# A change to a kernel

A Trainium2 kernel in Tile. Each change is traced through the code before it is run; then its result is given, and at the end why.

## The inputs

From the reference program:

~~~python
kernel_name = 'mk_conv_attn_hybrid_d4_conv_nchw256_0988f4'
~~~

The reference program's inputs, by name, type and shape:

~~~text
x: float32 [2, 256, 32, 32]
L0_conv_ln1_w: float32 [256]
L0_conv_ln1_b: float32 [256]
L0_conv_ln2_w: float32 [256]
L0_conv_ln2_b: float32 [256]
L0_conv_m1_in_w: float32 [256, 1024]
L0_conv_m1_in_b: float32 [1024]
L0_conv_m1_conv_w: float32 [512, 1, 4]
L0_conv_m1_conv_b: float32 [512]
L0_conv_m1_xproj_w: float32 [512, 48]
L0_conv_m1_dt_w: float32 [16, 512]
L0_conv_m1_dt_b: float32 [512]
L0_conv_m1_A_log: float32 [512, 16]
L0_conv_m1_D: float32 [512]
L0_conv_m1_out_w: float32 [512, 256]
L0_conv_m1_out_b: float32 [256]
L0_conv_m2_in_w: float32 [256, 1024]
L0_conv_m2_in_b: float32 [1024]
L0_conv_m2_conv_w: float32 [512, 1, 4]
L0_conv_m2_conv_b: float32 [512]
L0_conv_m2_xproj_w: float32 [512, 48]
L0_conv_m2_dt_w: float32 [16, 512]
L0_conv_m2_dt_b: float32 [512]
L0_conv_m2_A_log: float32 [512, 16]
L0_conv_m2_D: float32 [512]
L0_conv_m2_out_w: float32 [512, 256]
L0_conv_m2_out_b: float32 [256]
L1_conv_w1: float32 [128, 256, 7, 7]
L1_conv_b1: float32 [128]
L1_conv_w2: float32 [49, 128, 1, 1]
L1_conv_b2: float32 [49]
L2_attn_Wq: float32 [256, 256]
L2_attn_Wk: float32 [256, 256]
L2_attn_Wv: float32 [256, 256]
L2_attn_Wm: float32 [256, 256]
L2_attn_W1: float32 [512, 512]
L2_attn_W2: float32 [512, 256]
L2_attn_g1: float32 [256]
L2_attn_b1: float32 [256]
L2_attn_g2: float32 [256]
L2_attn_b2: float32 [256]
L2_ffn_gate_w: float32 [256, 16]
L2_ffn_gate_b: float32 [16]
L2_ffn_w1: float32 [16, 256, 512]
L2_ffn_w2: float32 [16, 256, 512]
L2_ffn_w3: float32 [16, 512, 256]
L3_attn_Wq: float32 [256, 256]
L3_attn_bq: float32 [256]
L3_attn_Wk: float32 [256, 256]
L3_attn_bk: float32 [256]
L3_attn_Wv: float32 [256, 256]
L3_attn_bv: float32 [256]
L3_ffn_gate_w: float32 [256, 16]
L3_ffn_gate_b: float32 [16]
L3_ffn_w1: float32 [16, 256, 512]
L3_ffn_w2: float32 [16, 256, 512]
L3_ffn_w3: float32 [16, 512, 256]
~~~

## The kernel

This version passes the check below. Parts that the changes do not touch are left out, as marked.

~~~python
from contextlib import ExitStack
from itertools import chain, islice
import concourse.bass as bass
import concourse.tile as tile
from concourse import mybir
from concourse.ap import dram_disjoint_views
from concourse.masks import make_identity
from concourse._compat import with_exitstack
F32 = mybir.dt.float32
I32 = mybir.dt.int32
BF16 = mybir.dt.bfloat16
AF = mybir.ActivationFunctionType
# ... lines 13 to 16 left out
P = 128
NB = 2
HW = 1024
W = 32
# ... lines 21 to 23 left out
NT = T // P
TC = 512
NCH = T // TC
TPC = TC // P
DI = 512
NDC = DI // P
# ... lines 30 to 32 left out
NTAP = 49
# ... lines 34 to 57 left out
class Net:
    def __init__(self, ctx, tc, cols, rows):
        self.tc, self.nc = tc, tc.nc
        nc = self.nc
        const = ctx.enter_context(tc.tile_pool(name="const", bufs=1))
# ... lines 63 to 72 left out
        self.one = const.tile([P, 1], F32, name="one")
# ... lines 74 to 83 left out
    def counters(self, const):
# ... lines 85 to 103 left out
        place = const.tile([P, 2 * NT], F32, name="place_of")
        for out, pattern, base, by in (
# ... lines 106 to 108 left out
            (place, [[P, 2 * NT]], -2 * T, 0),
# ... lines 110 to 117 left out
        nc.vector.tensor_copy(self.place16, place)
# ... lines 119 to 129 left out
    def rstd(self, out, var):
        self.nc.scalar.activation(out, var, AF.Sqrt, bias=self.eps5)
        self.nc.vector.reciprocal(out, out)
    def norm_rows(self, outs, ins, by=None):
        nc, n = self.nc, len(ins)
        mv = self.small.tile([P, n, 2], F32, tag="ln_mv", name="ln_mv")
        for i, a in enumerate(ins):
            st = self.small.tile([P, 6], F32, tag="ln_st", name="ln_st")
            nc.vector.bn_stats(out=st, in_=a)
            nc.vector.bn_aggr(out=mv[:, i, :], in_=st)
        rs = self.small.tile([P, n], F32, tag="ln_rs", name="ln_rs")
        self.rstd(rs, mv[:, :, 1])
        if by is nc.scalar:
            off = self.small.tile([P, n], F32, tag="ln_off", name="ln_off")
            nc.vector.scalar_tensor_tensor(off, mv[:, :, 0], -1.0, rs, ALU.mult, ALU.mult)
            for i, (o, a) in enumerate(zip(outs, ins)):
                nc.scalar.activation(
                    o, a, AF.Identity, scale=rs[:, i : i + 1], bias=off[:, i : i + 1]
                )
            return
        for i, (o, a) in enumerate(zip(outs, ins)):
            nc.vector.tensor_scalar(o, a, mv[:, i, 0:1], rs[:, i : i + 1], ALU.subtract, ALU.mult)
    def transposed(self, pool, tiles, cc, tag):
        ps = pool.tile([P, TC], F32, tag=tag, name=f"{tag}_t")
        for i, a in enumerate(tiles):
            self.nc.tensor.transpose(
                ps[:, i * P : (i + 1) * P], a[:, cc * P : (cc + 1) * P], self.ident
            )
        return ps
class GroupNorm:
    def __init__(self, net, pool, psum, x):
        self.net, self.pool, self.psum, self.x = net, pool, psum, x
        nc = net.nc
        self.grp = pool.tile([P, P], F32, name="gn_grp")
        nc.vector.memset(self.grp, 0.125)
        g3 = self.grp.rearrange("p (g j) -> p g j", j=8)
        nc.gpsimd.affine_select(
            out=g3, in_=g3, compare_op=ALU.is_ge, fill=0.0, base=0,
            pattern=[[-8, 16], [0, 8]], channel_multiplier=1,
        )
        nc.gpsimd.affine_select(
            out=g3, in_=g3, compare_op=ALU.is_ge, fill=0.0, base=7,
            pattern=[[8, 16], [0, 8]], channel_multiplier=-1,
        )
    def image(self, b):
        net, nc, pool, x = self.net, self.net.nc, self.pool, self.x
        n = NCC
        mv = pool.tile([P, n, 2], F32, name=f"gn_mv{b}")
        for cc in range(NCC):
            st = net.small.tile([P, 2, 6], F32, tag="gn_st", name=f"gn_st{b}{cc}")
            for h in range(2):
                nc.vector.bn_stats(out=st[:, h, :], in_=x[:, cc, b, h * 512 : (h + 1) * 512])
            nc.vector.bn_aggr(out=mv[:, cc, :], in_=st.rearrange("p h s -> p (h s)"))
        ps = self.psum.tile([P, TC], F32, tag="ht", name=f"gn_ps{b}")
        nc.tensor.matmul(ps[:, :n], lhsT=self.grp, rhs=mv[:, :, 0], start=True, stop=True)
        gm = pool.tile([P, n], F32, name=f"gn_gm{b}")
        nc.vector.tensor_copy(gm, ps[:, :n])
        d = pool.tile([P, n], F32, name=f"gn_d{b}")
        nc.vector.tensor_sub(d, mv[:, :, 0], gm)
        nc.vector.tensor_mul(d, d, d)
        nc.vector.tensor_add(d, d, mv[:, :, 1])
        ps = self.psum.tile([P, TC], F32, tag="ht", name=f"gn_ps2{b}")
        nc.tensor.matmul(ps[:, :n], lhsT=self.grp, rhs=d, start=True, stop=True)
        rs = pool.tile([P, n], F32, name=f"gn_rs{b}")
        net.rstd(rs, ps[:, :n])
        for h in range(2):
            for cc in range(NCC):
                xh = x[:, cc, b, h * TC : (h + 1) * TC]
                nc.vector.tensor_scalar(
# ... lines 199 to 206 stand in the diff
        self.wpool, self.one, self.two, self.scanp, self.dram, self.ps_mm, self.ps_da, self.ps_ht = pools
# ... lines 208 to 213 stand in the diff
        self.in_sb = wpool.tile([P, NCC, DI], F32, tag="in_w", name=f"{m}_in_sb")
        nc.sync.dma_start(self.in_sb, in_w[:, :, :DI])
        self.xp_sb = wpool.tile([P, NDC, XD], F32, tag="xproj_w", name=f"{m}_xp_sb")
        nc.sync.dma_start(self.xp_sb, xproj_w)
        self.dt_sb = wpool.tile([RANK, DI], F32, tag="dt_w", name=f"{m}_dt_sb")
        nc.sync.dma_start(self.dt_sb, dt_w)
        self.aneg = wpool.tile([P, NDC * NS], F32, tag="aneg", name=f"{m}_aneg", bufs=2)
        nc.scalar.activation(self.aneg, net.col(f"{m}_A_log", 0, NDC * NS), AF.Exp)
        nc.vector.tensor_scalar_mul(self.aneg, self.aneg, -1.0)
        self.state = wpool.tile([P, NS, NDC], F32, tag="state", name=f"{m}_state", bufs=2)
    def diagonals(self):
        self.taps = self.wpool.tile(
            [P, NDC * 4, P], F32, tag="taps", name=f"{self.m}_taps"
        )
        for i in range(NDC * 4):
            self.net.nc.gpsimd.tensor_scalar_mul(
                self.taps[:, i, :], self.net.ident, self.net.col(f"{self.m}_conv_w", i)
            )
            yield
    def load_rest(self):
        net, nc, m, wpool = self.net, self.net.nc, self.m, self.wpool
        in_w, out_w, xproj_w, dt_w = self.weights
        self.gate_sb = wpool.tile([P, NCC, DI], F32, tag="gate_w", name=f"{m}_gate_sb")
        nc.sync.dma_start(self.gate_sb, in_w[:, :, DI:])
        yield
        self.out_sb = wpool.tile([P, NDC, C], F32, tag="out_w", name=f"{m}_out_sb")
        nc.sync.dma_start(self.out_sb, out_w)
        self.skip = wpool.tile([P, NDC, P], F32, tag="skip", name=f"{m}_skip")
        for dc in range(NDC):
            nc.gpsimd.tensor_scalar_mul(self.skip[:, dc, :], net.ident, net.col(f"{m}_D", dc))
        yield
    @staticmethod
    def first(j):
        return j % (HW // TC) == 0
    def front(self, j, alone=False):
        net, nc, m, one, two = self.net, self.net.nc, self.m, self.one, self.two
# ... lines 250 to 256 stand in the diff
            nc.gpsimd.tensor_copy(pre[:, :, 0:3], self.carry)
        for mc in range(NDC):
            ps = self.ps_mm.tile([P, TC], F32, tag="mm", name=f"{m}_in_{j}_{mc}")
            for kc in range(NCC):
                nc.tensor.matmul(
                    ps, lhsT=self.in_sb[:, kc, mc * P : (mc + 1) * P], rhs=self.xt[:, kc, tok],
                    start=(kc == 0), stop=(kc == NCC - 1),
# ... lines 264 to 269 stand in the diff
            )
            nc.gpsimd.tensor_copy(self.carry, pre[:, :, TC : TC + 3])
        for dc in range(NDC):
            b = net.col(f"{m}_conv_b", dc)
            if alone and dc % 2:
                nc.vector.tensor_scalar(
                    xs[:, dc, :], pre[:, dc, 0:TC], net.col(f"{m}_conv_w", dc * 4), b,
                    ALU.mult, ALU.add,
                )
                for k in range(1, 4):
                    nc.vector.scalar_tensor_tensor(
                        xs[:, dc, :], pre[:, dc, k : k + TC],
                        net.col(f"{m}_conv_w", dc * 4 + k), xs[:, dc, :], ALU.mult, ALU.add,
                    )
                nc.scalar.activation(xs[:, dc, :], xs[:, dc, :], AF.Silu)
                continue
            ps = self.ps_mm.tile([P, TC], F32, tag="mm", name=f"{m}_conv_{j}_{dc}")
            for k in range(4):
                nc.tensor.matmul(
                    ps, lhsT=self.taps[:, dc * 4 + k, :], rhs=pre[:, dc, k : k + TC],
                    start=(k == 0), stop=(k == 3),
                )
                if k == 1:
                    yield
            nc.scalar.activation(xs[:, dc, :], ps, AF.Silu if alone else AF.Identity, bias=b)
            yield
        if not alone:
            nc.scalar.activation(xs, xs, AF.Silu)
            yield
        xd = two.tile([XD, TC], F32, tag="xd", name=f"{m}_xd_{j}")
        ps = self.ps_mm.tile([P, TC], F32, tag="mm", name=f"{m}_xd_ps_{j}")
        for dc in range(NDC):
            nc.tensor.matmul(
                ps[:XD, :], lhsT=self.xp_sb[:, dc, :], rhs=xs[:, dc, :],
                start=(dc == 0), stop=(dc == NDC - 1),
            )
            if dc == 1:
                yield
        nc.scalar.copy(xd, ps[:XD, :])
        bd = self.dram.tile([NS, TC], F32, tag="bd", name=f"{m}_bd_{j}")
        nc.scalar.dma_start(bd, xd[RANK : RANK + NS, :])
        yield
        ct = two.tile([P, TPC, NS], F32, tag="ct", name=f"{m}_ct_{j}")
        ps = self.ps_mm.tile([P, TC], F32, tag="mm", name=f"{m}_ct_ps_{j}")
        for i in range(TPC):
            nc.tensor.transpose(
                ps[:, i * XD : (i + 1) * XD], xd[:, i * P : (i + 1) * P], net.ident[:XD, :XD]
            )
        nc.scalar.copy(
            ct, ps[:, : TPC * XD].rearrange("p (i k) -> p i k", k=XD)[:, :, RANK + NS :]
        )
# ... lines 321 to 327 stand in the diff
            ps = pool.tile([P, TC], F32, tag=tag, name=f"{m}_dt_{j}_{dc}")
            nc.tensor.matmul(
                ps, lhsT=self.dt_sb[:, dc * P : (dc + 1) * P], rhs=xd[:RANK, :],
                start=True, stop=True,
            )
            b = net.col(f"{m}_dt_b", dc)
            nc.scalar.activation(e[:, dc, :], ps, AF.Abs, bias=b)
            if alone:
                nc.vector.tensor_scalar(delta[:, dc, :], ps, b, 0.0, ALU.add, ALU.max)
            else:
                nc.scalar.activation(delta[:, dc, :], ps, AF.Relu, bias=b)
            yield
        parts = [slice(dc, dc + 1) for dc in range(NDC)] if alone else [slice(0, NDC)]
        for a in parts:
            nc.scalar.activation(e[:, a, :], e[:, a, :], AF.Exp, scale=-1.0)
        yield
        for a in parts:
            nc.scalar.activation(ln[:, a, :], e[:, a, :], AF.Ln, bias=net.one)
        yield
        for dc in range(NDC):
            w = du[:, dc, :]
            if alone:
                nc.vector.tensor_scalar(w, e[:, dc, :], 1.0, -1.0, ALU.add, ALU.add)
            else:
                nc.scalar.activation(w, e[:, dc, :], AF.Identity, bias=net.one)
                nc.scalar.activation(w, w, AF.Identity, bias=net.minus_one)
            eng.tensor_sub(w, e[:, dc, :], w)
            yield
            eng.tensor_add(ln[:, dc, :], ln[:, dc, :], w)
            yield
            eng.tensor_add(delta[:, dc, :], delta[:, dc, :], ln[:, dc, :])
            yield
# ... lines 360 to 366 stand in the diff
        ya = self.two.tile([P, TPC, DI], F32, tag="ya", name=f"{m}_ya_{j}")
        yb = self.one.tile([P, TPC, DI], F32, tag="yb", name=f"{m}_yb_{j}")
        self.chunks[j] = xs, ya, yb
        G = 2
        half = [P, G, TC]
        def keep(n, hs):
            for g, h in enumerate(hs):
                nc.scalar.copy(state[:, n, g * G : (g + 1) * G], h[:, :, TC - 1])
        def rest(n, hs):
            for i in range(TPC):
                ps = self.ps_ht.tile([P, DI], F32, tag="ht", name=f"{m}_ht_{j}_{n}_{i}")
                for dc in range(NDC):
                    nc.tensor.transpose(
                        ps[:, dc * P : (dc + 1) * P], hs[dc // G][:, dc % G, i * P : (i + 1) * P],
                        net.ident,
# ... lines 382 to 389 stand in the diff
                    )
# ... lines 391 to 396 stand in the diff
            for g in range(NDC // G):
                h = scanp.tile(half, F32, tag="h", name=f"{m}_h_{j}_{n}_{g}", bufs=6)
                made = (nc.vector if start and n == 0 else nc.gpsimd).tensor_mul(
                    h, du[:, g * G : (g + 1) * G, :], b.unsqueeze(1).to_broadcast(half)
                )
                hs.append(h)
            self.product = made
            for dc in range(NDC):
                da = self.ps_da.tile([P, TC], F32, tag="da", name=f"{m}_da_{j}_{n}_{dc}")
                i = dc * NS + n
                nc.scalar.activation(
                    da, delta[:, dc, :], AF.Exp, scale=self.aneg[:, i : i + 1]
                )
                h = hs[dc // G][:, dc % G, :]
                nc.vector.tensor_tensor_scan(
                    h, da, h, 0.0 if first else state[:, n, dc : dc + 1], ALU.mult, ALU.add
                )
                next(before, None)
                if n or dc:
                    next(between, None)
            before = chain(before, rest(n, hs))
        for _ in between:
            pass
        return before
    def back(self, j, last=False):
        net, nc, m, xt = self.net, self.net.nc, self.m, self.xt
        y, *sums = self.chunks.pop(j)
        tok = slice(j * TC, (j + 1) * TC)
        gate = self.one.tile([P, NDC, TC], F32, tag="gate", name=f"{m}_gate_{j}")
        for dc in range(NDC):
            ps = self.ps_mm.tile([P, TC], F32, tag="mm", name=f"{m}_g_{j}_{dc}")
            for kc in range(NCC):
                nc.tensor.matmul(
                    ps, lhsT=self.gate_sb[:, kc, dc * P : (dc + 1) * P], rhs=xt[:, kc, tok],
                    start=(kc == 0), stop=(kc == NCC - 1),
                )
            nc.scalar.activation(
                gate[:, dc, :], ps, AF.Identity, bias=net.col(f"{m}_in_b", NDC + dc)
            )
            yield
        nc.scalar.activation(gate, gate, AF.Silu)
        yield
        if last:
            for cc in range(NCC):
                x = self.one.tile([P, TC], F32, tag="r", name=f"{m}_x_{j}_{cc}", bufs=3)
                at = j % (HW // TC) * TC
                nc.sync.dma_start(x, self.x[j // (HW // TC), cc, :, at : at + TC])
                nc.gpsimd.tensor_scalar_add(x, x, net.col(f"{m}_ln_b", cc))
                nc.gpsimd.tensor_add(xt[:, cc, tok], xt[:, cc, tok], x)
                yield
        for dc in range(NDC):
            ps = self.ps_mm.tile([P, TC], F32, tag="mm", name=f"{m}_y_{j}_{dc}")
            nc.tensor.matmul(
                ps, lhsT=self.skip[:, dc, :], rhs=y[:, dc, :], start=True, stop=False
            )
            for k, ya in enumerate(sums):
                for i in range(TPC):
                    nc.tensor.matmul(
# ... lines 455 to 462 stand in the diff
            if i % 2 == 0:
                ps = self.ps_mm.tile([P, TC], F32, tag="mm", name=f"{m}_out_{j}_{i}")
            a = ps[:, i % 2 * C : (i % 2 + 1) * C]
            nc.tensor.matmul(
                a, lhsT=net.ones_row, rhs=self.out_b, start=True, stop=False
            )
            for dc in range(NDC):
                nc.tensor.matmul(
                    a, lhsT=y[:, dc, i * P : (i + 1) * P], rhs=self.out_sb[:, dc, :],
                    start=False, stop=(dc == NDC - 1),
                )
            found.append(a)
            yield
        tiles = [o[:, i, :] for i in range(TPC)]
        net.norm_rows(tiles, found, nc.scalar)
        yield
        for cc in range(NCC):
            ps = net.transposed(self.ps_mm, tiles, cc, "mm")
            if last:
                nc.vector.scalar_tensor_tensor(
                    xt[:, cc, tok], ps, net.col(f"{m}_ln_w", cc), xt[:, cc, tok],
                    ALU.mult, ALU.add,
                )
                yield
                continue
            r = self.one.tile([P, TC], F32, tag="r", name=f"{m}_r_{j}_{cc}", bufs=3)
            nc.scalar.activation(
                r, ps, AF.Identity, scale=net.col(f"{m}_ln_w", cc), bias=net.col(f"{m}_ln_b", cc)
            )
            nc.gpsimd.tensor_add(xt[:, cc, tok], xt[:, cc, tok], r)
            if self.x is not None:
                x = self.one.tile([P, TC], F32, tag="r", name=f"{m}_x_{j}_{cc}", bufs=3)
                at = j % (HW // TC) * TC
                nc.sync.dma_start(x, self.x[j // (HW // TC), cc, :, at : at + TC])
                nc.gpsimd.tensor_add(xt[:, cc, tok], xt[:, cc, tok], x)
            yield
def paced(n, parts):
    taken = [0] * len(parts)
    for slot in range(n):
        for i, (steps, many, first, end) in enumerate(parts):
            while taken[i] < many and slot >= first + (end - first) * taken[i] / many:
                next(steps, None)
                taken[i] += 1
        yield
    for steps, *_ in parts:
        for _ in steps:
            pass
def both(a, b, n):
    for i, _ in enumerate(a):
        if i % n == n - 1:
            next(b, None)
    for _ in b:
        pass
def layer0(net, x, x_dram, m1, m2, load_image, taps, conv_dram, lg):
    tc, nc = net.tc, net.nc
    with (
        tc.tile_pool(name="m_w", bufs=1) as wpool,
        tc.tile_pool(name="m_one", bufs=1) as one,
        tc.tile_pool(name="m_two", bufs=2) as two,
        tc.tile_pool(name="m_scan", bufs=2) as scanp,
        tc.tile_pool(name="m_dram", bufs=2, space=DRAM) as dram,
        tc.tile_pool(name="m_mm", bufs=2, space=PSUM) as ps_mm,
        tc.tile_pool(name="m_ht", bufs=3, space=PSUM) as ps_ht,
        ExitStack() as last,
    ):
        ps_da = last.enter_context(tc.tile_pool(name="m_da", bufs=3, space=PSUM))
        xt = x.rearrange("p c b t -> p c (b t)")
        pools = (wpool, one, two, scanp, dram, ps_mm, ps_da, ps_ht)
        blocks = [
            Mamba(net, "m1", pools, xt, None, *m1), Mamba(net, "m2", pools, xt, x_dram, *m2)
        ]
        norm = GroupNorm(net, wpool, ps_ht, x)
        blocks[0].load()
        for _ in blocks[0].diagonals():
            pass
        load_image()
        for _ in blocks[0].load_rest():
            pass
        rows = net.first_rows(wpool, ["m1_out_b", "m2_out_b"])
        for m, r in zip(blocks, rows):
            m.out_b = r
        norm.image(0)
        def behind(m, steps):
            while True:
                with tc.issue_after(m.product.ins):
                    if next(steps, steps) is steps:
                        return
                yield
        units = [(m, j) for m in blocks for j in range(NCH)]
        norm.image(1)
        for _ in units[0][0].front(0, alone=True):
            pass
# ... lines 555 to 561 stand in the diff
                    a.load()
                fronts.append(a.front(k))
# ... lines 564 to 572 stand in the diff
                steps += [(islice(aside, n), n, 40, 63)]
            else:
                last.close()
                m.ps_da = last.enter_context(tc.tile_pool(name="m_da2", bufs=2, space=PSUM))
# ... lines 577 to 602 stand in the diff
        acc = {2: taps.bank(ps_ht.tile([P, TC], F32, tag="ht", name="early_acc2"))}
        both(taps.convolve(0, pair, acc), done[0], 3)
        taps.read(acc, lg)
class Taps:
    def __init__(self, net, pool, keep, x, w1, w2):
        self.net, self.pool, self.keep, self.w1 = net, pool, keep, w1
        self.x = x.rearrange("p c b (h w) -> p c b h w", w=W)
        self.bias = keep.tile([2 * NTAP, 1], F32, name="taps_bias")
        nc = net.nc
        self.w2_sb = pool.tile([P, NTAP], F32, tag="w2", name="w2_sb", bufs=1)
        nc.scalar.dma_start(self.w2_sb, w2)
    def make(self, psum, dram):
        net, nc, pool = self.net, self.net.nc, self.pool
        self.made = [dram.tile([P, 14, NTAP], F32, name=f"taps_{u}") for u in range(7)]
        parts = [(u, k) for u in range(7) for k in range(0, 14, 4)]
        loaded = []
        def load():
            u, k = parts[len(loaded)]
            n = min(4, 14 - k)
            w = pool.tile([P, 4, P], F32, tag="w1", name=f"w1_{u}_{k}", bufs=3)
            nc.sync.dma_start(
                w[:, :n, :], self.w1[:, u, k // NCC : (k + n) // NCC].rearrange("p v c o -> p (v c) o")
            )
            loaded.append(w)
        load()
        load()
        for i, (u, k) in enumerate(parts):
            if len(loaded) < len(parts):
                load()
            w = loaded[i]
            n = min(4, 14 - k)
            ps = psum.tile([P, TC], F32, tag="mm", name=f"w1t_{u}_{k}")
            for a in range(n):
                nc.tensor.transpose(ps[:, a * P : (a + 1) * P], w[:, a, :], net.ident)
            wt = pool.tile([P, TC], F32, tag="w1t", name=f"w1ts_{u}_{k}", bufs=1)
            nc.scalar.copy(wt[:, : n * P], ps[:, : n * P])
            yield
            ps = psum.tile([P, TC], F32, tag="mm", name=f"taps_ps_{u}_{k}")
            for a in range(n):
                nc.tensor.matmul(
                    ps[:, a * NTAP : (a + 1) * NTAP], lhsT=wt[:, a * P : (a + 1) * P],
                    rhs=self.w2_sb, start=True, stop=True,
                )
            out = pool.tile([P, 4, NTAP], F32, tag="taps", name=f"taps_sb_{u}_{k}", bufs=3)
            nc.scalar.copy(
                out[:, :n, :], ps[:, : n * NTAP].rearrange("p (i t) -> p i t", t=NTAP)
            )
            nc.sync.dma_start(self.made[u][:, k : k + n, :], out[:, :n, :])
            yield
        b2, = net.first_rows(pool, ["l1_b2"])
        nc.vector.memset(self.bias, 0.0)
        ps = psum.tile([P, TC], F32, tag="mm", name="bias_ps")
        nc.tensor.matmul(
            ps[:NTAP, 0:1], lhsT=self.w2_sb, rhs=net.col("l1_b1"), start=True, stop=False
        )
        nc.tensor.matmul(
            ps[:NTAP, 0:1], lhsT=b2, rhs=net.ones_row[:, 0:1], start=False, stop=True
        )
        nc.vector.tensor_copy(self.bias[:NTAP, :], ps[:NTAP, 0:1])
        yield
    ORDER = (3, 0, 1, 2)
    def load(self, u, flat):
        nc = self.net.nc
        w = flat[:, : 28 * NTAP].rearrange("p (a k t) -> p a k t", k=2, t=NTAP)
        if u == 3:
            nc.gpsimd.memset(w[:, :, 1, :], 0.0)
        for k in range(2):
            if u + 4 * k < 7:
                nc.sync.dma_start(w[:, :, k, :], self.made[u + 4 * k])
        return w.rearrange("p a k t -> p a (k t)")
# ... lines 673 to 675 left out
    def convolve(self, b, pair, acc):
        nc = self.net.nc
        for u in self.ORDER:
            r0 = 6 - 2 * u
            for v in (3, 0, 1, 2, 4, 5, 6):
                ci, co = max(0, 2 * v - 6), max(0, 6 - 2 * v)
                n = W - abs(2 * v - 6)
                for kc in range(NCC):
                    lhsT = pair[u][:, v * NCC + kc, :]
# ... lines 685 to 694 left out
    def read(self, acc, lg):
        nc = self.net.nc
        for k, bank in acc.items():
            rows = 3 if k == 2 else 8
            src = bank.rearrange("m (r a) (h c) -> m a r c h", a=2, c=2)
            for a in range(2):
                to, at = lg[:, a, 8 * k : 8 * k + rows], src[:, a, :rows]
                if a:
                    nc.vector.tensor_scalar_add(to, at, self.bias)
                else:
                    nc.scalar.activation(to, at, AF.Identity, bias=self.bias)
# ... lines 706 to 712 left out
def layer1(ctx, net, x, t, taps, lg0):
    tc, nc = net.tc, net.nc
    per = HW // P
    H = W // 2
    one = ctx.enter_context(tc.tile_pool(name="c_one", bufs=1))
    two = ctx.enter_context(tc.tile_pool(name="c_two", bufs=2))
    with (
        tc.tile_pool(name="c_pair", bufs=4) as pairs,
        tc.tile_pool(name="c_acc", bufs=1, space=PSUM) as ps_acc,
        tc.tile_pool(name="c_ps", bufs=1, space=PSUM) as ps2,
    ):
        pair = {
            u: taps.load(u, pairs.tile([P, 28 * NTAP], F32, tag="pair", name=f"pair_{u}"))
            for u in taps.ORDER
        }
        lg, xk = {0: lg0}, {}
        def convolve(b):
            acc = {
                k: taps.bank(ps_acc.tile([P, TC], F32, tag=f"acc{k}", name=f"acc{k}"))
                for k in range(3)
            }
            yield from taps.convolve(b, pair, acc)
            lg[b] = taps.logits(taps.keep.tile([P, 40 * W], F32, tag="lg", name=f"lg{b}"))
            taps.read(acc, lg[b])
# ... lines 737 to 739 left out
        nc.vector.tensor_reduce(
            eye[:, 3 : 3 + H], net.ident.rearrange("p (g h) -> p h g", h=H), AX.X, ALU.add
# ... lines 742 to 746 left out
        nc.vector.tensor_reduce(
            half, net.ident.rearrange("p (r c h) -> p c r h", c=2, h=H), AX.XY, ALU.add
# ... lines 749 to 753 left out
        def turn(b):
            xk[b] = one.tile([P, per, C], F32, tag="xk", name=f"xk{b}")
            for q in range(per):
                ps = ps2.tile([P, TC], F32, tag="a", name=f"xk_{b}_{q}", bufs=2)
                r = q % 4 * 4
                for cc in range(NCC):
                    xs = two.tile([P, 4, 2, H], F32, tag="xs", name=f"xs_{b}_{q}_{cc}")
                    nc.gpsimd.tensor_copy(xs, x6[:, cc, b, q // 4, r : r + 4])
                    nc.tensor.transpose(
                        ps[:, cc * P : (cc + 1) * P], xs.rearrange("p r c h -> p (r c h)"),
# ... lines 764 to 767 left out
        def weigh(b, psum, tag):
# ... lines 769 to 784 left out
            def diagonals(q):
                bd = band[q % 2]
                a = att[:, q, :].rearrange("p (u v) -> p u v", v=7)
                prod = two.tile([P, 7, H, 7], F32, tag="prod", name=f"prod_{b}_{q}")
# ... lines 789 to 793 left out
                diag = two.tile([P, 7, H], F32, tag="diag", name=f"diag_{b}_{q}")
                nc.vector.tensor_reduce(diag, prod, AX.X, ALU.add)
                for r in range(4):
                    p = slice(32 * r, 32 * r + 32)
                    for c in range(2):
# ... lines 799 to 801 left out
                        else:
                            nc.scalar.activation(o, d, AF.Copy, scale=s)
            diagonals(0)
            for q in range(per):
# ... lines 806 to 817 left out
                bt = two.tile([P, 3 * P], F32, tag="bt", name=f"bts_{b}_{q}")
# ... lines 819 to 830 left out
def softmax_last(net, pool, a, n, w):
# ... lines 832 to 837 left out
    nc.vector.tensor_reduce(sm, a, AX.X, ALU.add)
    nc.vector.reciprocal(sm, sm)
    nc.vector.tensor_mul(a, a, sm.unsqueeze(2).to_broadcast([P, n, w]))
def elu1(net, pool, out, ps, tag):
# ... lines 842 to 845 left out
    nc.vector.scalar_tensor_tensor(out, ps, 0.0, e, ALU.max, ALU.add)
def linear_attention(net, t, weigh, then, wq, wkv, wm, w1, w2):
    tc, nc = net.tc, net.nc
    per = HW // P
    with (
        tc.tile_pool(name="a_one", bufs=1) as one,
        tc.tile_pool(name="a_two", bufs=2) as two,
        tc.tile_pool(name="a_a", bufs=2, space=PSUM) as ps_a,
        tc.tile_pool(name="a_mm", bufs=2, space=PSUM) as ps_mm,
        tc.tile_pool(name="a_c", bufs=2, space=PSUM) as ps_c,
        tc.tile_pool(name="a_kv", bufs=1, space=PSUM) as ps_kv,
    ):
# ... lines 858 to 873 left out
        def enter(j):
            z = two.tile(sh, F32, tag="z", name=f"z_{j}")
# ... lines 876 to 883 left out
        def reduce(b):
            kv = [ps_kv.tile([P, TC], F32, tag=f"kv{g}", name=f"kv_{b}_{g}") for g in range(NCC)]
            for i in range(per):
# ... lines 887 to 893 left out
                kk = two.tile([P, C], F32, tag="kk", name=f"kk_{ti}")
                elu1(net, two, kk, ps[:, :C], "ek")
# ... lines 896 to 903 left out
            kvd = two.tile([P, NCC, P], F32, tag="kvd", name=f"kvd_{b}")
            ksd = two.tile([P, NCC, P], F32, tag="ksd", name=f"ksd_{b}")
# ... lines 906 to 913 left out
            kvt = two.tile([P, NCC, P], F32, tag="kvd", name=f"kvt_{b}")
            nc.scalar.copy(kvt.rearrange("p g c -> p (g c)"), ps[:, : NCC * P])
            ps = ps_mm.tile([P, TC], F32, tag="mm", name=f"kvm_{b}")
            kvm = two.tile([P, NCC, C], F32, tag="kvm", name=f"kvm_{b}")
# ... lines 918 to 924 left out
        def attend(j):
            _, ksd = keys[j * NB // NCH]
            tok = slice(j * TC, (j + 1) * TC)
            msg = two.tile([P, NCC, TC], F32, tag="msg", name=f"msg_{j}")
            for g in range(NCC):
# ... lines 930 to 935 left out
                qq = two.tile([P, TC], F32, tag="qq", name=f"qq_{j}_{g}")
                elu1(net, two, qq, ps, "eq")
                den = ps_a.tile([P, TC], F32, tag="a", name=f"den_{j}_{g}")
                nc.tensor.matmul(den, lhsT=ksd[:, g, :], rhs=qq, start=True, stop=True)
                zz = two.tile([P, TC], F32, tag="zz", name=f"zz_{j}_{g}")
# ... lines 941 to 944 left out
        def merge(j):
            kvm, _ = keys[j * NB // NCH]
            msg = kept.pop(("msg", j))
            mm = two.tile(sh, F32, tag="mo", name=f"mo_{j}")
# ... lines 949 to 958 left out
            ml = two.tile([P, NCC, TC], F32, tag="ml", name=f"ml_{j}")
            for cc in range(NCC):
                ps = net.transposed(ps_mm, tiles, cc, "mm")
                nc.scalar.activation(
                    ml[:, cc, :], ps, AF.Identity,
                    scale=net.col("l2_g1", cc), bias=net.col("l2_b1", cc),
                )
            kept["ml", j] = ml
        def layers(j):
            ml = kept.pop(("ml", j))
            tok = slice(j * TC, (j + 1) * TC)
            hh = two.tile([P, 4, TC], F32, tag="hh", name=f"hh_{j}")
# ... lines 971 to 979 left out
            mo = two.tile(sh, F32, tag="m2", name=f"m2_{j}")
# ... lines 981 to 989 left out
        def leave(j):
            mo = kept.pop(("mo", j))
# ... lines 992 to 998 left out
        for stage, j in (
# ... lines 1000 to 1004 left out
        ):
            stage(j)
# ... lines 1007 to 1043 left out
def softmax_attention(net, t, combine, then, scores):
    tc, nc = net.tc, net.nc
    per = HW // P
    scale = 1.0 / 16.0
    with (
        tc.tile_pool(name="s_one", bufs=1) as one,
        tc.tile_pool(name="s_two", bufs=2) as two,
        tc.tile_pool(name="s_y", bufs=4) as ypool,
        tc.tile_pool(name="s_mm", bufs=4, space=PSUM) as ps_mm,
        tc.tile_pool(name="s_sc", bufs=2, space=PSUM) as ps_sc,
    ):
# ... lines 1055 to 1057 left out
        def enter(j):
            n = 1 if j == 0 else 2
            sums = combine(j, ypool, n)
            z = two.tile([P, TPC, C], F32, tag="zj", name=f"zj_{j}")
# ... lines 1062 to 1097 left out
        for stage, j in (
            (enter, 0), (enter, 1), (project, 0), (enter, 2), (project, 1), (enter, 3),
        ):
            stage(j)
        for i in range(NT):
# ... lines 1103 to 1117 left out
            nc.vector.tensor_scalar_mul(mx, mx, -scale)
            pr = two.tile([P, HW], F32, tag="pr", name=f"pr_{i}")
            sm = net.small.tile([P, 1], F32, tag="sm", name=f"sm_{i}")
            nc.scalar.activation(pr, sc, AF.Exp, bias=mx, scale=scale, accum_out=sm)
            nc.vector.reciprocal(sm, sm)
            pt = two.tile([P, per, P], F32, tag="pt", name=f"pt_{i}")
# ... lines 1124 to 1139 left out
            nc.vector.scalar_tensor_tensor(
                t[:, i, :], ps[:, :C], sm, t[:, i, :], ALU.mult, ALU.add
# ... lines 1142 to 1147 left out
class Gate:
# ... lines 1149 to 1170 left out
        ps = psum.tile([P, TC], F32, tag="mm", name=f"{layer}_g_{lo}")
# ... lines 1172 to 1187 left out
    def choose(self, j):
# ... lines 1189 to 1195 left out
        for k in range(2):
# ... lines 1197 to 1202 left out
            if k == 0:
                nc.vector.scalar_tensor_tensor(pr, hot, -3e38, pr, ALU.mult, ALU.add)
def combine(net, gate, t, j, pool, n=TPC):
    nc, layer = net.nc, gate.layer
    y = pool.tile([P, 2, TPC, C], F32, tag="yl", name=f"{layer}_yl_{j}")
    for i in range(0, TPC, n):
        for k, eng in enumerate((nc.sync, nc.scalar)):
            at = k * T + j * TC + i * P
            eng.dma_start(
                y[:, k, i : i + n],
                gate.yd[at : at + n * P, :].rearrange("(i p) c -> p i c", p=P),
            )
    for i in range(TPC):
        ti = j * TPC + i
        for k in range(2):
            nc.vector.scalar_tensor_tensor(
                t[:, ti, :], y[:, k, i, :], gate.weight[:, k, ti : ti + 1], t[:, ti, :],
                ALU.mult, ALU.add,
# ... lines 1221 to 1223 left out
def route(net, one, ps_mm, hot, weight):
# ... lines 1225 to 1237 left out
    nc.vector.tensor_tensor_scan(
        cum.rearrange("p e i -> p (e i)"), net.restart.rearrange("p e i -> p (e i)"),
        tot.rearrange("p e i -> p (e i)"), 0.0, ALU.mult, ALU.add,
    )
    steps = one.tile(es, F32, name="steps")
    nc.vector.tensor_tensor(
        steps, cum[:, :, NT - 1 : NT].to_broadcast(es),
# ... lines 1245 to 1247 left out
    nc.vector.tensor_reduce(groups, steps, AX.X, ALU.add)
    end = one.tile([P, NE], F32, name="end")
    nc.vector.tensor_tensor_scan(end, net.ones[:, :NE], groups, 0.0, ALU.mult, ALU.add)
    nc.vector.tensor_sub(groups, end, groups)
    nc.vector.tensor_sub(cum, cum, tot)
    nc.vector.scalar_tensor_tensor(
        cum, groups.unsqueeze(2).to_broadcast(es), float(P), cum, ALU.mult, ALU.add
    )
    place = one.tile(sh, F32, name="place")
    nc.vector.tensor_add(
        place, rank[:, : NT * NE].rearrange("p (i e) -> p i e", e=NE),
# ... lines 1259 to 1262 left out
    nc.vector.tensor_mul(tmp, hot, place.unsqueeze(1).to_broadcast([P, 2, NT, NE]))
    nc.vector.tensor_reduce(slot, tmp, AX.X, ALU.add)
# ... lines 1265 to 1279 left out
    nc.scalar.activation(gr[:, :, 0, :], gr[:, :, 0, :], AF.Copy, scale=net.part)
# ... lines 1281 to 1283 left out
    for k in range(n):
        if k % q == 0:
            last = nc.vector.tensor_tensor(
# ... lines 1287 to 1299 left out
    with net.tc.issue_after(last.ins):
# ... lines 1301 to 1307 left out
        nc.vector.tensor_reduce(ex, behind, AX.X, ALU.add)
# ... lines 1309 to 1319 left out
def experts(net, layer, gate, w_all, aside=lambda psum: ()):
    tc, nc = net.tc, net.nc
    with (
        tc.tile_pool(name=f"{layer}_w", bufs=4) as wpool,
        tc.tile_pool(name=f"{layer}_one", bufs=1) as one,
        tc.tile_pool(name=f"{layer}_two", bufs=2) as two,
        tc.tile_pool(name=f"{layer}_x", bufs=3) as xpool,
        tc.tile_pool(name=f"{layer}_wlast", bufs=PART) as wlast,
        tc.tile_pool(name=f"{layer}_xlast", bufs=PART) as xlast,
        tc.tile_pool(name=f"{layer}_h", bufs=2, space=PSUM) as ps_h,
        tc.tile_pool(name=f"{layer}_o", bufs=1, space=PSUM) as ps_o,
        tc.tile_pool(name=f"{layer}_mm", bufs=2, space=PSUM) as ps_mm,
        tc.tile_pool(name=f"{layer}_xt", bufs=1, space=PSUM) as ps_xt,
    ):
        zd = gate.zd
        yd = dram_disjoint_views(gate.yd, NG)
        expert, used, source, target = gate.route(one, ps_mm)
        used = nc.values_load(used[0:1, 0:1], min_val=0, max_val=NG)
        for _ in aside(ps_mm):
            pass
        def load(g, xpool=xpool, wpool=wpool):
            x = xpool.tile([P, C], F32, tag="x", name=f"x_{g}")
            nc.gpsimd.indirect_dma_start(
                out=x, out_offset=None, in_=zd[:, :],
                in_offset=bass.IndirectOffsetOnAxis(ap=source[:, g : g + 1], axis=0),
                bounds_check=T - 1, oob_is_err=False,
            )
            e = nc.sync.value_load(expert[0:1, g : g + 1], min_val=0, max_val=NE - 1)
            w = wpool.tile([P, 12, 256], F32, tag="we", name=f"we_{g}")
            nc.sync.dma_start(w, w_all[bass.ds(e, 1)].rearrange("o p s c -> p (o s) c"))
            return x, w
        def turned(g, x):
# ... lines 1352 to 1356 left out
            xt = two.tile([P, NCC * P], F32, tag="xt", name=f"xts_{g}")
            nc.vector.tensor_copy(xt, ps[:, : NCC * P])
            return xt
        def up(g, xt, w):
# ... lines 1361 to 1372 left out
            hid = two.tile([P, HID], F32, tag="hid", name=f"hid_{g}")
# ... lines 1374 to 1389 left out
        def run(first, end, ahead=()):
            loaded = dict(ahead)
            for g in range(first, min(first + PART - 1, end)):
                if g not in loaded:
                    loaded[g] = load(g)
            xt, last = turned(first, loaded[first][0]), None
            for g in range(first, end + 1):
                if g + PART - 1 < end and g + PART - 1 not in loaded:
                    loaded[g + PART - 1] = load(g + PART - 1)
# ... lines 1399 to 1402 left out
                if g > first:
                    down(g - 1, last, loaded[g - 1][1])
                last = hid
# ... lines 1406 to 1411 left out
        run_used(SOME, [(g, load(g, xlast, wlast)) for g in range(SOME, SOME + PART)])
@with_exitstack
def conv_attn_hybrid(ctx: ExitStack, tc: tile.TileContext, a: dict, out: bass.AP):
    nc = tc.nc
    net = Net(ctx, tc, a["cols"], a["rows"])
    main = ctx.enter_context(tc.tile_pool(name="main", bufs=1))
# ... lines 1418 to 1420 left out
    with tc.tile_pool(name="conv_w", bufs=2) as convw:
# ... lines 1422 to 1425 left out
        taps = Taps(net, convw, main, x, a["l1_w1"], a["l1_w2"])
        layer0(
# ... lines 1428 to 1430 left out
            lambda: load_x(1), taps, conv_dram, lg,
# ... lines 1432 to 1434 left out
    with (
        tc.tile_pool(name="counters", bufs=1) as counters,
        tc.tile_pool(name="gate", bufs=2) as gpool,
        tc.tile_pool(name="gate_dram", bufs=1, space=DRAM) as gdram,
    ):
        with ExitStack() as first:
            weigh = layer1(first, net, x, t, taps, lg)
# ... lines 1442 to 1447 left out
        with tc.tile_pool(name="scores", bufs=1) as spool:
# ... lines 1449 to 1455 left out
        with (
            tc.tile_pool(name="f_sb", bufs=2) as sb,
            tc.tile_pool(name="f_y", bufs=4) as ypool,
            tc.tile_pool(name="f_ps", bufs=4, space=PSUM) as ps_f,
        ):
            for b in range(NB):
                o = [sb.tile([P, HW], F32, tag=f"o{cc}", name=f"out_{b}_{cc}") for cc in range(NCC)]
                for a in range(2):
                    for _ in combine(net, gates[1], t, 2 * b + a, ypool, 1 if b == a else 2):
                        pass
                    for cc in range(NCC):
                        tiles = [t[:, (2 * b + a) * TPC + i, :] for i in range(TPC)]
                        ps = net.transposed(ps_f, tiles, cc, "mm")
                        to = o[cc].rearrange("p (r a h c) -> p a r c h", a=2, h=W // 2, c=2)
                        nc.scalar.copy(
                            to[:, a], ps.rearrange("p (r c h) -> p r c h", c=2, h=W // 2)
# ... lines 1472 to 1474 left out
def _layout(i):
# ... lines 1476 to 1481 left out
    for m, ln in (("m1", "ln1"), ("m2", "ln2")):
# ... lines 1483 to 1492 left out
        cols[f"{m}_ln_w"] = columns(i[f"L0_conv_{ln}_w"][s])
        cols[f"{m}_ln_b"] = columns(i[f"L0_conv_{ln}_b"][s])
# ... lines 1495 to 1538 left out
~~~

## The check

Each version is built for the chip and then run in the instruction-level simulator with its race detector on. The run must end, and the outputs must be finite and agree with the reference within bounds. A version can fail by a data race, a semaphore race, a deadlock, NaN or inf, wrong values, a read of memory that it has not written, or a refusal by the build. The simulator fills memory that was never written with NaN and refuses most reads of bytes that still belong to an earlier tile. Tile gives a tile its slot at its first write; tiles of one tag take their slots in the order in which the code first writes them, while other ready work may be reordered; a deadlock over slots is found when the kernel is built.

## Change 1, to the kernel above

~~~diff
--- before.py
+++ after.py
@@ -199,8 +199,11 @@
                     xh, xh, gm[:, cc : cc + 1], rs[:, cc : cc + 1], ALU.subtract, ALU.mult
                 )
 class Mamba:
-    ASIDE = 10
+    ASIDE = 0
+    ADDED = {2: "stage", 5: "stage", 12: "gate"}
+    LATER = 2
     GATED = 9
+    ENTER = 4
     HEAD = 22
     def __init__(self, net, m, pools, xt, x, in_w, out_w, xproj_w, dt_w):
         self.net, self.m, self.xt, self.x = net, m, xt, x
@@ -208,6 +211,7 @@
         self.weights = in_w, out_w, xproj_w, dt_w
         self.chunks = {}
         self.carry = None
+        self.due = {}
     def load(self):
         net, nc, m, wpool = self.net, self.net.nc, self.m, self.wpool
         in_w, out_w, xproj_w, dt_w = self.weights
@@ -250,7 +254,6 @@
         eng = nc.vector if alone else nc.gpsimd
         tok = slice(j * TC, (j + 1) * TC)
         pre = one.tile([P, NDC, 3 + TC], F32, tag="pre", name=f"{m}_pre_{j}")
-        xs = two.tile([P, NDC, TC], F32, tag="xs", name=f"{m}_xs_{j}", bufs=3)
         if self.first(j):
             nc.gpsimd.memset(pre[:, :, 0:3], 0.0)
         else:
@@ -264,6 +267,7 @@
                 )
             nc.scalar.activation(pre[:, mc, 3:], ps, AF.Identity, bias=net.col(f"{m}_in_b", mc))
             yield
+        xs = two.tile([P, NDC, TC], F32, tag="xs", name=f"{m}_xs_{j}")
         if not self.first(j + 1):
             self.carry = self.wpool.tile(
                 [P, NDC, 3], F32, tag="carry", name=f"{m}_carry_{j}", bufs=2
@@ -321,7 +325,7 @@
         yield
         delta = two.tile([P, NDC, TC], F32, tag="delta", name=f"{m}_delta_{j}")
         e = one.tile([P, NDC, 3 + TC], F32, tag="pre", name=f"{m}_e_{j}")[:, :, :TC]
-        ln = one.tile([P, NDC, TC], F32, tag="gate", name=f"{m}_ln_{j}")
+        ln = one.tile([P, NDC, TC], F32, tag="stage", name=f"{m}_ln_{j}")
         du = two.tile([P, NDC, TC], F32, tag="du", name=f"{m}_du_{j}")
         for dc in range(NDC):
             pool, tag = (self.ps_ht, "ht") if alone and dc else (self.ps_mm, "mm")
@@ -360,7 +364,7 @@
             eng.tensor_mul(w, delta[:, dc, :], xs[:, dc, :])
             yield
         self.chunks[j] = xs, bd, ct, delta, du
-    def scan(self, j, before, between, start=False):
+    def scan(self, j, before, between, start=False, last=False):
         net, nc, m, scanp = self.net, self.net.nc, self.m, self.scanp
         xs, bd, ct, delta, du = self.chunks[j]
         state, first = self.state, self.first(j)
@@ -382,8 +386,15 @@
                     )
                 yield
                 c = ct[:, i, n : n + 1]
-                if n in (0, self.ASIDE):
-                    nc.scalar.activation((yb if n else ya)[:, i, :], ps, AF.Copy, scale=c)
+                to = {1: ya, self.ASIDE: yb}.get(n)
+                if n in self.ADDED:
+                    if i == 0:
+                        tag = "stage" if last else self.ADDED[n]
+                        aside = self.one.tile([P, TPC, DI], F32, tag=tag, name=f"{m}_s_{j}_{n}")
+                        self.due[n + self.LATER] = yb, aside
+                    to = aside
+                if to is not None:
+                    nc.scalar.activation(to[:, i, :], ps, AF.Copy, scale=c)
                 else:
                     nc.vector.scalar_tensor_tensor(
                         ya[:, i, :], ps, c, ya[:, i, :], ALU.mult, ALU.add
@@ -391,6 +402,8 @@
                 if i == 0 and first:
                     keep(n, hs)
         for n in range(NS):
+            if n in self.due:
+                nc.gpsimd.dma_start(*self.due.pop(n), accum_op=ALU.add)
             b = scanp.tile([P, TC], F32, tag="b", name=f"{m}_b_{j}_{n}", bufs=4)
             nc.sync.dma_start(b, bd[n].partition_broadcast(P))
             hs = []
@@ -455,8 +468,9 @@
                         ps[:, i * P : (i + 1) * P], lhsT=ya[:, i, dc * P : (dc + 1) * P],
                         rhs=net.ident, start=False, stop=(k == 1 and i == TPC - 1),
                     )
-            nc.vector.tensor_mul(y[:, dc, :], ps, gate[:, dc, :])
-            yield
+            nc.vector.tensor_mul(gate[:, dc, :], ps, gate[:, dc, :])
+            yield
+        y = gate
         o = self.one.tile([P, TPC, C], F32, tag="o", name=f"{m}_o_{j}")
         found = []
         for i in range(TPC):
@@ -555,7 +569,7 @@
         before, done = iter(()), []
         aside = taps.make(ps_mm, conv_dram)
         for u, (m, j) in enumerate(units):
-            steps = [(b, Mamba.GATED, 0, 35) for b in done]
+            steps = [(b, Mamba.GATED, 0, 18) for b in done]
             fronts = []
             for a, k in units[u + 1 : u + 2]:
                 if k == 0:
@@ -564,9 +578,10 @@
             if u == NCH - 2:
                 steps.append((behind(m, blocks[1].diagonals()), NDC * 4, 22, 38))
             rest = m.load_rest() if u and j == 0 else iter(())
-            steps += [(f, Mamba.HEAD, 0, 38) for f in fronts]
+            steps += [(f, Mamba.ENTER, 9 if u else 0, 18) for f in fronts]
+            steps += [(f, Mamba.HEAD - Mamba.ENTER, 18, 38) for f in fronts]
             steps += [(rest, 1, 37, 38)]
-            steps += [(f, 16, 38, 62) for f in fronts] + [(b, 7, 40, 61) for b in done]
+            steps += [(f, 16, 38, 62) for f in fronts] + [(b, 7, 39, 53) for b in done]
             steps += [(rest, 1, 62, 63)]
             if u + 1 < len(units):
                 n = 9 if u else 12
@@ -577,26 +592,26 @@
                 ps_acc = last.enter_context(tc.tile_pool(name="m_acc", bufs=1, space=PSUM))
                 def place(u):
                     pool, tag, w = {
-                        3: (one, "pre", TC + 3), 0: (two, "xs", TC), 1: (two, "delta", TC),
-                        2: (two, "du", TC),
+                        3: (one, "pre", TC + 3), 0: (two, "delta", TC), 1: (two, "du", TC),
+                        2: (two, "xs", TC),
                     }[u]
-                    a = pool.tile(
-                        [P, NDC, w], F32, tag=tag, name=f"early_{u}",
-                        bufs=3 if tag == "xs" else None,
-                    )
-                    return taps.load(u, a.rearrange("p d t -> p (d t)"))
-                pair = {u: place(u) for u in taps.ORDER}
+                    a = pool.tile([P, NDC, w], F32, tag=tag, name=f"early_{u}")
+                    pair[u] = taps.load(u, a.rearrange("p d t -> p (d t)"))
+                pair = {}
+                for k in taps.ORDER[:3]:
+                    place(k)
                 def early():
                     for k in range(2):
                         a = ps_acc.tile([P, TC], F32, tag="acc", name=f"early_acc{k}")
                         acc = {k: taps.bank(a)}
                         yield from taps.convolve(0, pair, acc)
                         taps.read(acc, lg)
+                steps += [((place(k) for k in taps.ORDER[3:]), 1, 18, 19)]
                 steps += [(early(), 112, 3, 63)]
             own = m.back(j, u + 1 == len(units))
             if u + 1 == len(units):
                 steps += [(islice(own, 7), 7, 44, 62)]
-            before = m.scan(j, before, paced(63, steps), u == 0)
+            before = m.scan(j, before, paced(63, steps), u == 0, u + 1 == len(units))
             done = [own]
         for _ in before:
             pass
~~~

### Trace

1. The diff, in order.
   - Constants: `ASIDE` goes from 10 to 0; `ADDED = {2: "stage", 5: "stage", 12: "gate"}`, `LATER = 2` and `ENTER = 4` are new.
   - `__init__`: a dict `self.due`.
   - `front`: `xs` drops to the pool's 2 buffers and is created after the input matmuls; `ln` moves from tag "gate" to a new one-slot tag "stage" in `one`.
   - `scan`: new argument `last`. `rest` sends n=1 to `ya`, n=0 to `yb`, and n in `ADDED` to a new tile `aside`, registered in `self.due`. The top of the n loop issues an accumulating GpSimd DMA from `aside` into `yb`.
   - `back`: the product goes to `gate`, then `y = gate`.
   - `layer0`: new pacing, a late `place(2)`, permuted early tags, and `last` passed to `scan`.

2. Sizes and tags. `ya`, `yb`, `aside`, `gate` and `ln` are each 4 x 512 fp32, or 8 KiB per partition. "stage" adds one such slot and `xs` gives one up, so SBUF growth is about nil. PSUM tags are unchanged.

3. Operand legality. `nc.gpsimd.dma_start(*self.due.pop(n), accum_op=ALU.add)` has destination `yb` and source `aside`, both fp32 tiles in SBUF. The Trainium skill's DMA page ties accumulation during DMA to the GpSimd queue, which is the queue used. The shapes agree. Legal.

4. Does n=0 initialise `yb`, and n=1 `ya`, before anything is added to them? `rest` generators are chained in the order of n, so rest(0) writes `yb` by `AF.Copy` and rest(1) writes `ya`. The first DVE addition to `ya` comes from n=3, as 2 is in `ADDED`. Both are overwritten before being added to. That closes.

5. When does each part of `aside` get written, relative to the DMA? `rest(n, hs)` has `for i in range(TPC)` with TPC = 4. Each trip does four transposes, then `yield`, and only after the yield the scale that writes `to[:, i, :]`. So the first `next` writes nothing, the second writes i=0, the third i=1, the fourth i=2, and the fifth i=3. The only consumer inside the loop is `next(before, None)`, once for each dc; NDC = 512 // 128 = 4.

6. First trips by hand, unit 0, where `before = iter(())`.
   - n=0: four nexts find nothing; then rest(0) is chained on.
   - n=1: dc=0 transposes rest(0) i=0. dc=1 writes i=0, dc=2 writes i=1, dc=3 writes i=2 and transposes i=3. rest(1) is chained.
   - n=2: dc=0 writes rest(0) i=3, ends that generator, and in the same `next` runs rest(1) to its first yield. dc=1 to 3 write its i=0, 1, 2. rest(2) is chained.
   - n=3: dc=0 writes rest(1) i=3 and transposes rest(2) i=0. dc=1 creates `aside`, sets `self.due[4] = yb, aside`, and writes `aside[:, 0, :]`. dc=2 writes i=1. dc=3 writes i=2, transposes i=3 and stops at the yield.
   - n=4: the top of the loop comes first. `4 in self.due` holds, so the DMA of the whole `aside` into `yb` is traced here. Only afterwards, at dc=0, does `next(before)` run the scale that writes `aside[:, 3, :]`.

7. Could something else advance `before` by the missing step? `between` is `paced(63, steps)`, and its parts are `done` generators, fronts, `aside` of taps, diagonals, `rest` of the loads, early work and, in the last unit, `own`; none is the scan's `before`. The whole drain `for _ in before` stands after the last unit. For later units the leftover entering a scan is the end of rest(NS-2) plus rest(NS-1): n=0 dc=0 finishes the former and starts the latter, so the lag is the same. Nothing supplies the step.

8. What does the DMA read in `aside[:, 3, :]`? Tile builds dependencies from accesses in the order traced, so the later write becomes a write after the read, not a source for it. The slot is the single "stage" slot. In unit 0 its previous holder is `ln` of `front(0, alone=True)`, written in full by the Ln activations and finished before the scan. So a quarter of the source, 2 KiB per partition, still belongs to the earlier tile `ln`. The simulator refuses such a read. This happens on every schedule, as the trace order fixes it.

9. The other entries. n=5: rest(5) runs during n=6, and the DMA is at the top of n=7 with i=3 still to come. n=12 does the same with the DMA at the top of n=14. All three share the fault.

10. Could a slot deadlock on "stage" stop the build first? `aside` of n=2 is first written in trip n=3 and last touched in trip n=4. `aside` of n=5 is first written in trip n=6. `ln` is the front's 22nd step: 4 input yields, 8 convolution, 1 Silu, about 3 for xd, bd and ct, 4 dt, 1 Exp, 1 Ln. It is paced near slot 37, while trip n=7 starts near slot 3 + 24 = 27. The tenures follow one another without interleaving.

11. Tag "gate". `back` takes 4 + 1 + 4 = 9 steps by slot 18, then 4 output steps from slot 39, at 14/7 = 2 slots each, so its last read of `gate` falls near slot 47. `aside` for n=12 is first written in trip n=13, from slot 3 + 48 = 51 on. In the last unit `last` sends it to "stage" instead, since `own` writes its gate from slot 44. No cycle.

12. `y = gate`: each dc reads `ps` and `gate[:, dc, :]` into the same place on VectorE, elementwise at equal addresses, after `gate` was filled by Silu. The output matmuls read all four slices afterwards. `xs` is still read through the old `y` by the skip matmul before that. Closed.

13. `place(2)` late: slot 18 or so. `convolve` looks up `pair[2]` after three of the four u in `ORDER`, near step 42 of 112, about slot 3 + 60 x 42/112 = 25. The name exists by then.

14. Weighing. Tags, pacing and the DMA's legality hold as printed. The certain fault is `LATER = 2`: the accumulate is traced one `next` before the last quarter of `aside` is written, in the first scan already. The lost contribution would also give wrong values, but the refused read of bytes still owned by `ln` comes first. The forecast is a stale or unwritten read.

Verdict before the run: it reads memory that it has not written, or goes out of bounds (chance of passing: 4 in 100).

### Result

The version read memory that it had not written, or went out of bounds.

~~~text
RuntimeError: Attempt to read data for sbuf tensor m1_s_0_2_458 (id: 64) accessed memory that's potentially conflicting with
  - m1_ln_0_273 (line 328, id: 47)
~~~

## Trying a fix

Steps 6 and 8 of the trace found this fault. The message's `m1_s_0_2_458` is the `aside` of n=2 in chunk 0, and `m1_ln_0_273` is the earlier holder of the one "stage" slot. `LATER = 2` set it off, for all three keys of `ADDED`.

~~~diff
--- before.py
+++ after.py
@@ -202,5 +202,5 @@
     ASIDE = 0
     ADDED = {2: "stage", 5: "stage", 12: "gate"}
-    LATER = 2
+    LATER = 3
     GATED = 9
     ENTER = 4
~~~

The last quarter of each `aside` is written at dc=0 of trip n+2, so a DMA at the top of trip n+3 follows it. The keys become 5, 8 and 15; 63 steps between mean 16 trips, so 15 is reached. "stage" is let go near slot 31, before `ln` near 37, and the n=5 tile starts in trip 6. The longer tenures bring a small deadlock risk; the hurried single `yb` slot is a larger unknown. Chance of passing: 85 in 100.

The patched version passed the check.

The run confirms that with the DMA one trip later the check passes, deadlock over slots and the reference comparison included; nothing was run on a chip. The patch cures the fault: the whole `aside` is traced as written before it is read. It gives up one trip of slot reuse, as "stage" and "gate" are held longer. Issuing the DMA in `rest` behind the scale of `i == TPC - 1` would be another place to mend.

## Why change 1 failed

Dependencies follow the order in which the code traces accesses, so a write traced after a read cannot supply that read. This rests on the code's trace order and on the check's refusal of stale bytes. Before the change each scale or addition was also traced one `next` after its own transposes, but apart from the additions into `ya` the only reader of `ya` and `yb` was `back`. In the next unit its reads were paced from about slot 20, long after trip n=1, dc=0 had run the end of the leftover `rest`; in the last unit they came after the drain of `before`. A chip would be harmed: by the code, the DMA adds the slot's older data, at first that of `ln`, to `yb` in place of the last quarter.

The trace in hindsight. The forecast was right. Steps 5, 6 and 8 hold and decided it: four calls a trip, a fifth needed, and `ln` as the slot's previous holder.

Step 11 puts the last read of `gate` near slot 47. By `(b, 7, 39, 53)` the four output steps fall at slots 39, 41, 43 and 45, so the last read is traced at slot 45. In the last unit the first write of the new `gate`, at slot 44, is therefore traced one slot before it, which step 11 did not weigh.

The slot timings in steps 10 and 11 are estimates. The patched version, whose tags and pacing are the same, passed; for the check that settles the doubts about deadlock, `gate` and `place(2)`, and the one raised in the try about the single `yb` slot.

To carry over. When a generator yields before its last write and a consumer is issued at a fixed loop index, count the `next` calls that reach that last write and confirm the consumer is traced after it.
